# A change to a kernel

A Trainium2 kernel in raw Bass. Each change is traced through the code before it is run; then its result is given, and at the end why.

## The inputs

From the reference program:

~~~python
kernel_name = 'mk_adj_resnorm_d1_adj_r2_423bc6'
~~~

The reference program's inputs, by name, type and shape:

~~~text
x: float32 [16, 512, 384]
adj: float32 [16, 512, 512]
L0_gnn_wq: float32 [384, 384]
L0_gnn_bq: float32 [384]
L0_gnn_wk: float32 [384, 384]
L0_gnn_bk: float32 [384]
L0_gnn_wv: float32 [384, 384]
L0_gnn_bv: float32 [384]
L0_gnn_wo: float32 [384, 384]
L0_gnn_bo: float32 [384]
L0_gnn_w1: float32 [384, 1536]
L0_gnn_b1: float32 [1536]
L0_gnn_w2: float32 [1536, 384]
L0_gnn_b2: float32 [384]
L0_gnn_alpha1: float32 [384]
L0_gnn_gamma1: float32 [384]
L0_gnn_alpha2: float32 [384]
L0_gnn_gamma2: float32 [384]
~~~

## The kernel

This version passes the check below. Parts that the changes do not touch are left out, as marked.

~~~python
from contextlib import ExitStack
import concourse.bass as bass
from concourse import mybir
FP32 = mybir.dt.float32
FP32R = mybir.dt.float32r
ALU = mybir.AluOpType
ACT = mybir.ActivationFunctionType
P = 128
B, N, D = 16, 512, 384
H = 8
DH = D // H
F = 1536
TT = N // P
KT = D // P
JT = F // P
LAST = B - 1
EPS_RMS = 1e-6
EPS_LN = 1e-5
BIG = 3.0e38
DMA = 16
def pieces_of_head(h):
    out, f, end = [], h * DH, (h + 1) * DH
    while f < end:
        t = f // P
        n = min(end, (t + 1) * P) - f
        out.append((t, f - t * P, f - h * DH, n))
        f += n
    return out
def heads_of_tile(t):
    return [h for h in range(H) if any(p[0] == t for p in pieces_of_head(h))]
LO = 64
V_COLS = LO + DH
ROWS = 16
assert H * ROWS == P and DH == KT * ROWS and LO == DH + ROWS
CTX_PARTS = V_COLS // ROWS
STACK_DMAS = [2 * len(heads_of_tile(t)) for t in range(KT)]
PAIRS = 2 * H
AHEAD = 3
SIDE = {0: ["k2"], 1: ["v0", "v1"], 2: ["v2", "v3"], 6: ["q0"], 8: ["k0"], 10: ["q1"], 12: ["k1"], 14: ["q2"]}
XT_AT = (2, 3, 4)
PROLOGUE_USES = ["q0", "k0", "q1", "k1", "q2"]
VALUES = ["v0", "v1", "v2", "v3"]
PARTS_HI = {"q": (0, 2), "k": (0,)}
WO_STEPS = ["q0", "k0", "q1", "k1"]
W1_PARTS = 2
W1_COLS = F // W1_PARTS
PROJECTIONS = [f"{kind}{t}" for t in range(KT) for kind in "qk"]
SHARED_USES = [s for p in range(PAIRS) for s in ([f"pv{(p // 2 - 1) % H}"] if p % 2 else []) + SIDE.get(p, [])]
assert len(SHARED_USES) % 2 == 0
def left_out(step, b):
    if not isinstance(b, int):
        return False
    if b == 0 and step in ("pv7", *VALUES):
        return True
    return b == LAST and step in PROLOGUE_USES
def batch_of(step, b):
    if step == "pv7":
        return b - 1
    return b + 1 if step in PROLOGUE_USES else b
def shared_bank(step, prologue=False):
    return (PROLOGUE_USES if prologue else SHARED_USES).index(step) % 2
# ... lines 62 to 71 left out
def steps_of(p, b, kinds):
    return [(s, s[:-1], int(s[-1])) for s in SIDE.get(p, []) if s[:-1] in kinds and not left_out(s, b)]
def pair_at(b, p):
    return b + p // PAIRS, p % PAIRS // 2, p % 2
def pairs_of(b, p):
    if isinstance(b, int) and not 0 <= b + p // PAIRS < B:
        return []
    return [pair_at(b, p)]
def wait_past(eng, sem, value):
    if isinstance(value, int) and value <= 0:
        return
    eng.wait_ge(sem, value)
def wait_apart(eng, sem, value, passed):
    if isinstance(value, int):
        wait_past(eng, sem, value)
    else:
        eng.compute_val(value)
        eng.wait_ge(passed, 1)
        eng.wait_ge(sem, value)
class Shared:
    def __init__(self, nc, stack):
        def sb(name, shape, dt=FP32):
            return stack.enter_context(nc.sbuf_tensor(name, shape, dt))
        def sem(name):
            return stack.enter_context(nc.semaphore(name))
# ... lines 97 to 111 left out
        self.minus_half = sb("minus_half", [P, TT])
        self.bv_c = sb("bv_c", [P, KT])
        self.b1_c = sb("b1_c", [P, JT])
# ... lines 115 to 117 left out
        self.squares = sb("squares", [P, D], mybir.dt.bfloat16)
        self.sum_sq = sb("sum_sq", [P, TT])
        self.mean_sq = sb("mean_sq", [P, TT])
        self.rms = sb("rms", [P, TT])
        self.consts_ready = sem("consts_ready")
# ... lines 123 to 143 left out
    def store_context(self, sp, ctx_dram, b, h):
        sp.wait_ge(self.ctx_staged, H * b + h + 1)
        sp.dma_start(ctx_dram[b, h * ROWS:(h + 1) * ROWS, :, :].rearrange("r k n -> k r n"),
                     self.ctx_stage[0:V_COLS, h % 2, :]).then_inc(self.ctx_stored[h % 2], DMA)
    def load_x1_rows(self, sp, x, b):
        sp.dma_start(self.x1, x[b].rearrange("(t p) d -> p t d", p=P)).then_inc(self.x1_rows_loaded, DMA)
    def load_context(self, sp, ctx_dram, b):
        sp.dma_start(self.ctx_raw[:, :, :], ctx_dram[b]).then_inc(self.ctx_loaded, DMA)
    def invert_sums(self, dve, b, part):
        dve.wait_ge(self.ctx_loaded, DMA * (b + 1))
        wait_past(dve, self.ctx_divided, KT * b)
        cols = slice(part * P, (part + 1) * P)
        self.nc.vector.reciprocal(self.inv_sum[:, cols], self.ctx_raw[:, KT, cols]).then_inc(self.sum_inverted, 1)
    def divide_context(self, pool, b):
        pool.wait_ge(self.ctx_loaded, DMA * (b + 1))
        for k in range(KT):
            pool.tensor_tensor(self.ctx_raw[:, k, :], self.ctx_raw[:, k, :], self.ctx_raw[:, KT + 1 + k, :], ALU.add)\
                .then_inc(self.ctx_added, 1)
        pool.wait_ge(self.sum_inverted, TT * (b + 1))
        for k in range(KT):
            pool.wait_ge(self.ctx_added, KT * b + k + 1)
            pool.tensor_tensor(self.ctx_raw[:, k, :], self.ctx_raw[:, k, :], self.inv_sum[:, :], ALU.mult)\
                .then_inc(self.ctx_divided, 1)
    def context_high(self, act, ctx_hi, b, k):
        act.wait_ge(self.ctx_divided, KT * b + k + 1)
        wait_past(act, self.wo_ready, TT * b)
        self.nc.scalar.activation(ctx_hi[:, k, :], self.ctx_raw[:, k, :], ACT.Identity,
                                  bias=self.bv_c[:, k:k + 1]).then_inc(self.ctx_hi_done, 1)
    def context_low(self, dve, ctx_hi, ctx_lo, b, k):
        dve.wait_ge(self.ctx_hi_done, KT * b + k + 1)
        self.nc.vector.scalar_tensor_tensor(out=ctx_lo[:, k, :], in0=self.ctx_raw[:, k, :],
                                            scalar=self.bv_c[:, k:k + 1], in1=ctx_hi[:, k, :].bitcast(FP32),
                                            op0=ALU.add, op1=ALU.subtract).then_inc(self.ctx_split, 1)
    def add_bo(self, pool, b):
        pool.wait_ge(self.x1_rows_loaded, DMA * (b + 1))
        for t in range(TT):
            pool.tensor_tensor(self.x1[:, t, :], self.x1[:, t, :], self.bo_b[:, :], ALU.add)\
                .then_inc(self.xbo_ready, 1)
    def first_residual(self, dve, bank, b, t):
        dve.wait_ge(self.wo_ready, TT * b + t + 1)
        dve.wait_ge(self.xbo_ready, TT * b + t + 1)
        self.nc.vector.tensor_tensor(self.x1[:, t, :], bank[:, 0:D], self.x1[:, t, :], ALU.add)\
            .then_inc(self.resid1_ready, 1)
    def first_square(self, act, b, t):
        act.wait_ge(self.resid1_ready, TT * b + t + 1)
        wait_past(act, self.squared1, TT * b + t)
        self.nc.scalar.activation(self.squares[:, :], self.x1[:, t, :], ACT.Square,
                                  accum_out=self.sum_sq[:, t:t + 1]).then_inc(self.squared1, 1)
    def first_power(self, pool, b, t):
        wait_apart(pool, self.squared1, TT * b + t + 1, self.consts_ready)
        pool.tensor_scalar(self.mean_sq[:, t:t + 1], self.sum_sq[:, t:t + 1], 1.0 / D, EPS_RMS,
                           ALU.mult, ALU.add).then_inc(self.mean1_ready, 1)
        pool.wait_ge(self.mean1_ready, TT * b + t + 1)
        pool.tensor_tensor(self.rms[:, t:t + 1], self.mean_sq[:, t:t + 1], self.minus_half[:, t:t + 1], ALU.pow)\
            .then_inc(self.rms1_ready, 1)
    def first_scale(self, dve, b, t):
        dve.wait_ge(self.rms1_ready, TT * b + t + 1)
        self.nc.vector.scalar_tensor_tensor(out=self.x1[:, t, :], in0=self.x1[:, t, :], scalar=self.rms[:, t:t + 1],
                                            in1=self.alpha1_b[:, :], op0=ALU.mult, op1=ALU.mult)\
            .then_inc(self.scaled1, 1)
    def add_gamma(self, pool, b, t):
        pool.wait_ge(self.scaled1, TT * b + t + 1)
        pool.tensor_tensor(self.x1[:, t, :], self.x1[:, t, :], self.gamma1_b[:, :], ALU.add)\
            .then_inc(self.x1_ready, 1)
# ... lines 208 to 216 left out
    def transpose_x1(self, pe, banks, b):
        pe.wait_ge(self.x1_ready, TT * (b + 1))
        pe.wait_ge(self.resid1_ready, TT * (b + 1))
        for k in range(KT):
            for t in range(TT):
                last = self.nc.tensor.transpose(banks[k][:, t * P:(t + 1) * P], self.x1[:, t, k * P:(k + 1) * P],
                                                self.ident[:, :])
            last.then_inc(self.x1_transposed, 1)
    def x1T_high(self, act, bank, b, k):
        act.wait_ge(self.x1_transposed, KT * b + k + 1)
        self.nc.scalar.activation(self.in_hi[:, k, :], bank[:, :], ACT.Copy).then_inc(self.x1T_hi_done, 1)
    def x1T_low(self, dve, bank, b, k):
        dve.wait_ge(self.x1T_hi_done, KT * b + k + 1)
        self.nc.vector.tensor_tensor(self.in_lo[:, k, :], bank[:, :], self.in_hi[:, k, :].bitcast(FP32),
                                     ALU.subtract).then_inc(self.x1T_lo_done, 1)
def attention_phase(nc, shared, x, xT, adj, wq, bqT, wk, bkT, wv, bvT, wo, bo, w1, b1T, alpha1, gamma1,
                    ctx_dram):
    ctx = ExitStack()
    with ctx:
        def sb(name, shape, dt=FP32):
            return ctx.enter_context(nc.sbuf_tensor(name, shape, dt))
        def pb(name, shape):
            return ctx.enter_context(nc.psum_tensor(name, shape, FP32))
        def sem(name):
            return ctx.enter_context(nc.semaphore(name))
# ... lines 242 to 270 left out
        consts_ready = shared.consts_ready
# ... lines 272 to 299 left out
        def w1_part(i):
            spare = adj_first[:, 2 * (i % 2):2 * (i % 2) + 2, :].rearrange("p t n -> p (t n)")[:, 0:W1_COLS]
            raw = spare if i in (2, 3) else w1_raw[:, i % 2, :]
            k, cols = i // W1_PARTS, slice(i % W1_PARTS * W1_COLS, (i % W1_PARTS + 1) * W1_COLS)
            return raw, w1[k * P:(k + 1) * P, cols], shared.w1_hi[:, k, cols], shared.w1_lo[:, k, cols]
        x1T_banks = [ps_s[0], ps_s[1], ps_g[shared_bank("q2")]]
        def score_no(b, h, qt):
            return H * TT * b + TT * h + qt + 1
        def ring(h, qt):
            return (TT * h + qt) % 8
        def pair_no(b, h, pair):
            return 2 * H * b + 2 * h + pair + 1
        def proj_at(kind, t):
            return PROJECTIONS.index(f"{kind}{t}")
        def proj_no(b, kind, t):
            return 2 * KT * b + proj_at(kind, t) + 1
        def proj_hi_no(b, kind, t, parts):
            return 3 * KT * b + sum(len(PARTS_HI[s[0]]) for s in PROJECTIONS[:proj_at(kind, t)]) + parts
        def context_at(b, p):
            return pairs_of(b, p - 2) if p % 2 else []
        block = ctx.enter_context(nc.Block())
        @block.sync
        def _(sp):
            def load_xT(b):
                sp.dma_start(xT_raw[:, :, :], xT[b].rearrange("(k p) n -> p k n", p=P)).then_inc(xT_loaded, DMA)
            def load_adj(tile, b, pair, loaded):
                rows = adj[b, 2 * pair * P:2 * (pair + 1) * P, :]
                sp.dma_start(tile, rows.rearrange("(t p) k -> p t k", p=P)).then_inc(loaded, DMA)
            def load_adj_first(b):
                for pair in range(2):
                    load_adj(adj_first[:, 2 * pair:2 * pair + 2, :], b, pair, adj_first_loaded[pair])
            def load_adj_pair(b, pair):
                wait_apart(sp, logits_ready, score_no(b - 1, H - 1, 2 * pair + 1), consts_loaded)
                load_adj(adj_s[:, 2 * pair:2 * pair + 2, :], b, pair, adj_loaded[pair])
# ... lines 334 to 349 left out
            def load_w1(i):
                raw, src, _, _ = w1_part(i)
                sp.dma_start(raw, src).then_inc(w1_loaded[i], DMA)
            def load_ahead():
                for tile, vector in ((shared.bv_c, bvT), (shared.b1_c, b1T), (shared.bo_b, bo.partition_broadcast(P)),
                                     (shared.alpha1_b, alpha1.partition_broadcast(P)),
                                     (shared.gamma1_b, gamma1.partition_broadcast(P))):
                    sp.dma_start(tile[:, :], vector).then_inc(shared.consts_loaded, DMA)
                load_w1(0)
                load_w1(1)
# ... lines 360 to 374 left out
            def batch(b, last=False):
                for p in range(PAIRS):
                    if p == 0 and not last:
                        sp.wait_ge(xT_split, KT * (b + 1))
                        load_xT(b + 1)
                    if p == 1 and not last:
                        wait_apart(sp, logits_ready, score_no(b, 0, TT - 1), consts_loaded)
                        load_adj_first(b + 1)
                    if last:
                        seam(p)
                    if p == 8 and isinstance(b, int) and b == LAST - 1:
                        load_ahead()
                    if p == 3 and isinstance(b, int) and b == LAST - 1:
                        for par in range(2):
                            sp.wait_ge(ctx_stored[par], DMA * H // 2)
                        sp.wait_ge(wo_split, 1)
                        shared.load_context(sp, ctx_dram, 0)
                    if p in (11, 12) and not last:
                        load_adj_pair(b + 1, p - 11)
                    for step, kind, t in steps_of(p - 1, b, "qk"):
                        of = batch_of(step, b)
                        stack_projection(of, kind, t, of - 1)
                    for of, h, _ in context_at(b, p):
                        shared.store_context(sp, ctx_dram, of, h)
# ... lines 399 to 418 left out
        def _(pool):
            def xT_low(b, k):
                wait_apart(pool, xT_hi_done, KT * b + k + 1, consts_ready)
                pool.tensor_tensor(xT_lo[:, k, :], xT_raw[:, k, :], xT_hi[:, k, :].bitcast(FP32),
                                   ALU.subtract).then_inc(xT_split, 1)
            def split_w1(i):
                raw, _, hi, lo = w1_part(i)
                pool.wait_ge(w1_loaded[i], DMA)
                pool.tensor_copy(hi, raw).then_inc(w1_hi_done, 1)
                pool.wait_ge(w1_hi_done, i + 1)
                pool.tensor_tensor(lo, raw, hi.bitcast(FP32), ALU.subtract).then_inc(w1_lo_done, 1)
            def batch(b):
                for p in XT_AT:
                    xT_low(b + 1, p - XT_AT[0])
            def last_batch():
                pool.wait_ge(proj_ready, proj_no(LAST, "k", 2))
                split_w1(0)
                split_w1(1)
                pool.wait_ge(v_ready, TT * B)
                for kind in "qk":
                    pool.wait_ge(stacked[kind][KT - 1], DMA * STACK_DMAS[KT - 1] * B)
                split_w1(2)
                split_w1(3)
                pool.wait_ge(shared.consts_loaded, 5 * DMA)
                shared.add_bo(pool, 0)
                split_w1(4)
                split_w1(5)
                for t in range(TT):
                    shared.first_power(pool, 0, t)
                    if t > 0:
                        shared.add_gamma(pool, 0, t - 1)
                shared.add_gamma(pool, 0, TT - 1)
            pool.memset(v_s[:, :, :, DH:LO].bitcast(FP32), 1.0).then_inc(consts_ready, 1)
            pool.memset(shared.minus_half[:, :], -0.5).then_inc(consts_ready, 1)
            pool.memset(ident[:, :], 0.0).then_inc(consts_ready, 1)
            pool.wait_ge(consts_ready, 3)
            pool.affine_select(out=ident[:, :], in_=ident[:, :], compare_op=ALU.not_equal, fill=1.0,
                               base=0, pattern=[[-1, P]], channel_multiplier=1).then_inc(consts_ready, 1)
            for k in range(KT):
                xT_low(0, k)
            pool.wait_ge(wo_loaded, DMA)
            pool.tensor_copy(shared.wo_hi[:, :, :], wo_raw).then_inc(wo_hi_done, 1)
            pool.wait_ge(wo_hi_done, 1)
            pool.tensor_tensor(shared.wo_lo[:, :, :], wo_raw, shared.wo_hi[:, :, :].bitcast(FP32), ALU.subtract)\
                .then_inc(wo_split, 1)
            batch(0)
            with pool.Fori(1, LAST - 1) as b:
                batch(b)
            batch(LAST - 1)
            shared.divide_context(pool, 0)
            last_batch()
        @block.scalar
        def _(act):
# ... lines 472 to 484 left out
            def xT_high(b, k):
                act.wait_ge(xT_loaded, DMA * (b + 1))
                wait_past(act, v_ready, TT * b)
                nc.scalar.activation(xT_hi[:, k, :], xT_raw[:, k, :], ACT.Copy).then_inc(xT_hi_done, 1)
            def v_hi(b, kt):
                act.wait_ge(v_ready, TT * b + kt + 1)
                wait_past(act, pv_ready, H * b)
                nc.scalar.activation(v_s[:, kt, :, 0:DH],
                                     ps_g[shared_bank(f"v{kt}")][:, 0:D].rearrange("p (h d) -> p h d", h=H),
                                     ACT.Copy)\
                  .then_inc(v_hi_done, 1)
            def exponent(b, h, qt):
                at = ring(h, qt)
                wait_apart(act, logits_ready, score_no(b, h, qt), consts_ready)
                nc.scalar.activation(probs[:, at, :], probs[:, at, :], ACT.Exp, scale=-1.0,
                                     bias=neg_max[:, at:at + 1]).then_inc(exp_done, 1)
            def pT_high(b, h, pair):
                act.wait_ge(transposed, pair_no(b, h, pair))
                wait_past(act, pv_ready, H * b + h - 1)
                nc.scalar.activation(pT_hi[:, h % 2, 2 * pair:2 * pair + 2, :, :],
                                     ps_t[pair][:, :, :].rearrange("p q (k i) -> p q k i", k=TT), ACT.Copy)\
                  .then_inc(pT_hi_done, 1)
            def stage_context(b, h):
                act.wait_ge(pv_ready, H * b + h + 1)
                wait_past(act, ctx_stored[h % 2], DMA * (H // 2 * b + h // 2))
                bank = shared_bank(f"pv{h}")
                nc.scalar.activation(ctx_stage[0:V_COLS, h % 2, :], ps_g[bank][0:V_COLS, :], ACT.Copy)\
                  .then_inc(ctx_staged, 1)
            def seam(p):
                if p == 2:
                    act.wait_ge(shared.consts_loaded, 5 * DMA)
                    act.wait_ge(v_ready, TT * B)
                if p in (2, 3, 4):
                    shared.context_high(act, xT_hi, 0, p - 2)
            def first_square(p):
                for step in SIDE.get(p - 1, []):
                    if step in WO_STEPS:
                        shared.first_square(act, 0, WO_STEPS.index(step))
            def batch(b, last=False):
                for p in range(PAIRS):
                    pT_high(b, p // 2, p % 2)
                    for of, h, pair in pairs_of(b, p + AHEAD):
                        exponent(of, h, 2 * pair)
                        exponent(of, h, 2 * pair + 1)
                    if last:
                        first_square(p)
                    for of, h, _ in context_at(b, p):
                        stage_context(of, h)
                    for step, kind, t in steps_of(p, b, ("v", "q", "k")):
                        if kind == "v":
                            v_hi(b, t)
                        else:
                            project_hi(batch_of(step, b), kind, t, shared_bank(step))
                    if p in XT_AT and not last:
                        xT_high(b + 1, p - XT_AT[0])
                    if last:
                        seam(p)
            for k in range(KT):
                xT_high(0, k)
            act.wait_ge(consts_loaded, 2 * DMA)
            act.wait_ge(consts_ready, 4)
            act.wait_ge(bq_scaled, 1)
            def prologue_hi(step):
                project_hi(0, step[0], int(step[1]), shared_bank(step, prologue=True))
# ... lines 549 to 567 left out
        def _(dve):
            def project_lo(b, kind, t, bank):
                dve.wait_ge(proj_hi, proj_hi_no(b, kind, t, 1))
                bias = bq_c if kind == "q" else bk_c
                nc.vector.scalar_tensor_tensor(out=stage[kind][:, 1, :], in0=ps_g[bank][:, :],
                                               scalar=bias[:, t:t + 1], in1=stage[kind][:, 0, :].bitcast(FP32),
                                               op0=ALU.add, op1=ALU.subtract).then_inc(proj_lo, 1)
            def v_lo(b, kt):
                dve.wait_ge(v_hi_done, TT * b + kt + 1)
                nc.vector.tensor_tensor(v_s[:, kt, :, LO:V_COLS],
                                        ps_g[shared_bank(f"v{kt}")][:, 0:D].rearrange("p (h d) -> p h d", h=H),
                                        v_s[:, kt, :, 0:DH].bitcast(FP32), ALU.subtract).then_inc(v_lo_done, 1)
            def logits(b, h, pair):
                for qt in (2 * pair, 2 * pair + 1):
# ... lines 582 to 584 left out
                    if h == 0:
                        wait_apart(dve, adj_first_loaded[pair], DMA * (b + 1), consts_loaded)
                    elif h == 1:
                        wait_apart(dve, adj_loaded[pair], DMA * (b + 1), consts_loaded)
                    wait_apart(dve, transposed, pair_no(b, h, pair) - 4, consts_loaded)
                    nc.vector.tensor_tensor_reduce(out=probs[:, at, :], in0=ps_s[qt % 2][:, :],
                                                   in1=rows, scale=-1.0, scalar=BIG,
                                                   op0=ALU.add, op1=ALU.min,
                                                   accum_out=neg_max[:, at:at + 1]).then_inc(logits_ready, 1)
            def pT_low(b, h, pair):
                dve.wait_ge(pT_hi_done, pair_no(b, h, pair))
                s = slice(2 * pair, 2 * pair + 2)
                nc.vector.tensor_tensor(pT_lo[:, h % 2, s, :, :].rearrange("p q k i -> p (q k i)"),
                                        ps_t[pair][:, :, :].rearrange("p q n -> p (q n)"),
                                        pT_hi[:, h % 2, s, :, :].rearrange("p q k i -> p (q k i)").bitcast(FP32),
                                        ALU.subtract).then_inc(pT_lo_done, 1)
            def first_norm(p):
                for step in SIDE.get(p - 1, []):
                    if step in WO_STEPS:
                        t = WO_STEPS.index(step)
                        if t == 0:
                            dve.wait_ge(shared.consts_loaded, 5 * DMA)
                        shared.first_residual(dve, ps_g[shared_bank(step)], 0, t)
                        if t > 0:
                            shared.first_scale(dve, 0, t - 1)
                if p == PAIRS - 2:
                    shared.first_scale(dve, 0, TT - 1)
            def seam(p):
                if p == 3:
                    dve.wait_ge(shared.consts_loaded, 5 * DMA)
                if p in (3, 4, 5):
                    shared.context_low(dve, xT_hi, xT_lo, 0, p - 3)
                if p in (10, 12, 15):
                    shared.invert_sums(dve, 1, (10, 12, 15).index(p))
            def batch(b, last=False):
                for p in range(PAIRS):
                    for ahead in pairs_of(b, p + AHEAD):
                        logits(*ahead)
                    for step, kind, t in steps_of(p - 1, b, "qk"):
                        project_lo(batch_of(step, b), kind, t, shared_bank(step))
                    if last:
                        first_norm(p)
                    pT_low(b, p // 2, p % 2)
                    if p in (6, 8, 10, 12) and isinstance(b, int) and b == LAST - 1:
                        shared.invert_sums(dve, 0, (p - 6) // 2)
                    if last:
                        seam(p)
                    for _, _, kt in steps_of(p, b, "v"):
                        v_lo(b, kt)
            wide = probs[:, :, :].rearrange("p a n -> p (a n)")
            steps = 0
            for i, n in enumerate("qkv"):
                w_raw = wide[:, i * KT * D:(i + 1) * KT * D]
                dve.wait_ge(w_loaded[n], DMA)
                if n == "q":
                    nc.vector.tensor_scalar(w_raw, w_raw, DH ** -0.5, None, ALU.mult).then_inc(w_step, 1)
                    steps += 1
                    dve.wait_ge(w_step, steps)
                hi, lo = (w[n][:, :, :].rearrange("p k n -> p (k n)") for w in (w_hi, w_lo))
                nc.vector.tensor_copy(hi, w_raw).then_inc(w_step, 1)
                steps += 1
                dve.wait_ge(w_step, steps)
                nc.vector.tensor_tensor(lo, w_raw, hi.bitcast(FP32), ALU.subtract).then_inc(w_ready[n], 1)
                if n == "k":
                    dve.wait_ge(consts_loaded, 2 * DMA)
                    nc.vector.tensor_scalar(bq_c[:, :], bq_c[:, :], DH ** -0.5, None, ALU.mult)\
                        .then_inc(bq_scaled, 1)
            dve.wait_ge(bq_scaled, 1)
            dve.wait_ge(w_ready["v"], 1)
            def prologue_lo(step):
                project_lo(0, step[0], int(step[1]), shared_bank(step, prologue=True))
            for step in PROLOGUE_USES[:2]:
                prologue_lo(step)
# ... lines 658 to 672 left out
        def _(pe):
            def wait_for_bank(step, b):
                user, of = use_before(step, b)
                kind, no = user[:-1], int(user[-1])
                if kind == "v":
                    pe.wait_ge(v_lo_done, TT * of + no + 1)
                elif kind == "pv":
                    pe.wait_ge(ctx_staged, H * of + no + 1)
                elif isinstance(of, int) and of == B:
                    pe.wait_ge(shared.resid1_ready, WO_STEPS.index(user) + 1)
                else:
                    pe.wait_ge(proj_lo, proj_no(of, kind, no))
            def three_passes(out, pairs, done, split=None):
                n = 0
                for i, ((a_hi, a_lo), (b_hi, b_lo)) in enumerate(pairs):
                    if split is not None:
                        pe.wait_ge(split, i + 1)
                    for lhsT, rhs in ((a_hi, b_hi), (a_hi, b_lo), (a_lo, b_hi)):
                        last = nc.tensor.matmul(out, lhsT=lhsT, rhs=rhs, start=(n == 0),
                                                stop=(n == 3 * len(pairs) - 1))
                        n += 1
                last.then_inc(done, 1)
            def project(kind, t, bank, first=False):
                cols = slice(t * P, (t + 1) * P)
                three_passes(ps_g[bank][:, :],
                             [((w_hi[kind][:, k, cols], w_lo[kind][:, k, cols]),
                               (xT_hi[:, k, :], xT_lo[:, k, :])) for k in range(KT)], proj_ready,
                             split=xT_split if first else None)
            def project_v(kt):
                toks = slice(kt * P, (kt + 1) * P)
                three_passes(ps_g[shared_bank(f"v{kt}")][:, 0:D],
                             [((xT_hi[:, k, toks], xT_lo[:, k, toks]),
                               (w_hi["v"][:, k, :], w_lo["v"][:, k, :])) for k in range(KT)], v_ready)
# ... lines 706 to 745 left out
            def batch(b, last=False):
                for p in range(PAIRS):
                    for of, h, pair in pairs_of(b, p + AHEAD):
                        scores(of, h, 2 * pair)
                        scores(of, h, 2 * pair + 1)
                    transpose_probs(b, p // 2, p % 2)
                    for of, h, _ in context_at(b, p):
                        wait_for_bank(f"pv{h}", b)
                        attend(of, h)
                    for step, kind, t in steps_of(p, b, ("v", "q", "k")):
                        wait_for_bank(step, b)
                        if kind == "v":
                            project_v(t)
                        else:
                            of = batch_of(step, b)
                            if t == 0 and kind == "q":
                                pe.wait_ge(xT_split, KT * (of + 1))
                            project(kind, t, shared_bank(step))
                    if last:
                        project_out_at(p)
            def prologue_project(i):
                step = PROLOGUE_USES[i]
                pe.wait_ge(w_ready[step[0]], 1)
                if i in (2, 3):
                    pe.wait_ge(v_lo_done, i + 1)
                elif i > 3:
                    pe.wait_ge(proj_lo, i - 1)
                project(step[0], int(step[1]), shared_bank(step, prologue=True), first=i == 0)
            prologue_project(0)
            prologue_project(1)
            pe.wait_ge(consts_ready, 4)
            pe.wait_ge(w_ready["v"], 1)
            for kt in range(TT):
# ... lines 779 to 797 left out
def feed_forward_phase(nc, shared, x, ctx_dram, w2, b2, alpha2, gamma2, out):
    ctx = ExitStack()
    with ctx:
        def sb(name, shape, dt=FP32):
            return ctx.enter_context(nc.sbuf_tensor(name, shape, dt))
        def pb(name, shape):
            return ctx.enter_context(nc.psum_tensor(name, shape, FP32))
        def sem(name):
            return ctx.enter_context(nc.semaphore(name))
        BUFS = 3
        w1_hi, w1_lo = shared.w1_hi, shared.w1_lo
        w2_hi = sb("w2_hi", [P, JT, D], FP32R)
        w2_lo = sb("w2_lo", [P, JT, D], FP32R)
        ctx_hi = sb("ctx_hi", [P, KT, N], FP32R)
        ctx_lo = sb("ctx_lo", [P, KT, N], FP32R)
        x1, x1T_hi, x1T_lo = shared.x1, shared.in_hi, shared.in_lo
        hidden = sb("hidden", [P, BUFS, N])
        h_hi = sb("h_hi", [P, JT, N], FP32R)
        h_lo = sb("h_lo", [P, JT, N], FP32R)
        y = sb("y", [P, TT, D])
        z = sb("z", [P, TT, D])
        w2_raw = sb("w2_raw", [P, TT, D])
        squares = sb("squares2", [P, D], mybir.dt.bfloat16)
        b2_b = sb("b2_b", [P, D])
        alpha2_b = sb("alpha2_b", [P, D])
        gamma2_b = sb("gamma2_b", [P, D])
        b1_c, minus_half = shared.b1_c, shared.minus_half
        sum_sq = sb("sum_sq2", [P, TT])
        mean_sq = sb("mean_sq2", [P, TT])
        rms = sb("rms2", [P, TT])
        stats = sb("stats", [P, TT, 6])
        mean_var = sb("mean_var", [P, TT, 2])
        var_eps = sb("var_eps", [P, TT])
        inv_std = sb("inv_std", [P, TT])
        ps_h = [pb(f"ps_h{i}", [P, N]) for i in range(BUFS)]
        ps_x = [pb(f"ps_x{i}", [P, N]) for i in range(KT)]
        ps_y = [pb(f"ps_y{i}", [P, N]) for i in range(2)]
        chunk_loaded = [sem(f"chunk_loaded{i}") for i in range(3)]
        chunk_hi = sem("chunk_hi")
        chunk_lo = sem("chunk_lo")
        consts_loaded = sem("consts2_loaded")
        consts_ready = shared.consts_ready
        ctx_split, wo_ready, resid1_ready = shared.ctx_split, shared.wo_ready, shared.resid1_ready
        x1_transposed, x1T_lo_done = shared.x1_transposed, shared.x1T_lo_done
        up_ready = sem("up_ready")
        hidden_ready = sem("hidden_ready")
        h_hi_done = sem("h_hi_done")
        h_lo_done = sem("h_lo_done")
        down_ready = sem("down_ready")
        z_rows_loaded = sem("z_rows_loaded")
        xb2_ready = sem("xb2_ready")
        xg_ready = sem("xg_ready")
        resid2_ready = sem("resid2_ready")
        squared2 = sem("squared2")
        mean2_ready = sem("mean2_ready")
        rms2_ready = sem("rms2_ready")
        scaled2 = sem("scaled2")
        summed = sem("summed")
        stats_done = sem("stats_done")
        aggregated = sem("aggregated")
        var_ready = sem("var_ready")
        inv_std_ready = sem("inv_std_ready")
        out_ready = sem("out_ready")
        out_stored = sem("out_stored")
        def flat(a):
            return a.rearrange("p a b -> p (a b)")
        JC = JT // 3
        CHUNKS = []
        for j, buf in zip(range(0, JT, JC), (y, z, w2_raw)):
            CHUNKS.append((flat(buf[:, :, :]), w2[j * P:(j + JC) * P, :].rearrange("(j p) d -> p j d", p=P),
                           flat(w2_hi[:, j:j + JC, :]), flat(w2_lo[:, j:j + JC, :])))
        CHUNK_AT = {2: 0, 7: 1, 10: 2}
        CTX_AT = {4: 0, 5: 1, 6: 2}
        WO_AT = {8: 0, 9: 1, 10: 2, 11: 3}
        block = ctx.enter_context(nc.Block())
        @block.sync
        def _(sp):
            def rows(ap):
                return ap.rearrange("(t p) d -> p t d", p=P)
            def load_chunk(i):
                buf, src, _, _ = CHUNKS[i]
                sp.dma_start(buf.rearrange("p (j d) -> p j d", d=D), src).then_inc(chunk_loaded[i], DMA)
            def load_z_rows(b):
                sp.dma_start(z[:, :, :], rows(x[b])).then_inc(z_rows_loaded, DMA)
            def store(b, t):
                sp.wait_ge(out_ready, TT * b + t + 1)
                sp.dma_start(out[b, t * P:(t + 1) * P, :], z[:, t, :]).then_inc(out_stored, DMA)
            def batch(b, first=False, two_more=True, last=False):
                if two_more and not first:
                    wait_apart(sp, ctx_split, KT * (b + 2), consts_loaded)
                    shared.load_context(sp, ctx_dram, b + 2)
                if not first:
                    for t in (TT - 2, TT - 1):
                        store(b - 1, t)
                    wait_apart(sp, out_stored, DMA * TT * b, consts_loaded)
                    load_z_rows(b)
                if not last:
                    wait_apart(sp, xb2_ready, TT * (b + 1), consts_loaded)
                    wait_apart(sp, x1_transposed, KT * (b + 1), consts_loaded)
                    shared.load_x1_rows(sp, x, b + 1)
                if first:
                    sp.wait_ge(chunk_lo, 2)
                    load_z_rows(b)
                    for par in range(2):
                        sp.wait_ge(shared.ctx_stored[par], DMA * B * H // 2)
                    sp.wait_ge(ctx_split, KT * 2)
                    shared.load_context(sp, ctx_dram, 2)
                for t in (0, 1):
                    store(b, t)
            shared.store_context(sp, ctx_dram, LAST, H - 1)
            for i in range(len(CHUNKS)):
                load_chunk(i)
            for tile, vector in ((b2_b, b2), (alpha2_b, alpha2), (gamma2_b, gamma2)):
                sp.dma_start(tile[:, :], vector.partition_broadcast(P)).then_inc(consts_loaded, DMA)
            batch(0, first=True)
            with sp.Fori(1, LAST - 1) as b:
                batch(b)
            batch(LAST - 1, two_more=False)
            batch(LAST, two_more=False, last=True)
            for t in (TT - 2, TT - 1):
                store(LAST, t)
            sp.wait_ge(out_stored, DMA * TT * B)
        @block.gpsimd
        def _(pool):
            def second_power(b, t):
                wait_apart(pool, squared2, TT * b + t + 1, consts_ready)
                pool.tensor_scalar(mean_sq[:, t:t + 1], sum_sq[:, t:t + 1], 1.0 / D, EPS_RMS,
                                   ALU.mult, ALU.add).then_inc(mean2_ready, 1)
                pool.wait_ge(mean2_ready, TT * b + t + 1)
                pool.tensor_tensor(rms[:, t:t + 1], mean_sq[:, t:t + 1], minus_half[:, t:t + 1], ALU.pow)\
                    .then_inc(rms2_ready, 1)
            def inverse_std(b, t):
                wait_apart(pool, aggregated, TT * b + t + 1, consts_ready)
                pool.tensor_scalar(var_eps[:, t:t + 1], mean_var[:, t, 1:2], EPS_LN, None, ALU.add)\
                    .then_inc(var_ready, 1)
                pool.wait_ge(var_ready, TT * b + t + 1)
                pool.tensor_tensor(inv_std[:, t:t + 1], var_eps[:, t:t + 1], minus_half[:, t:t + 1], ALU.pow)\
                    .then_inc(inv_std_ready, 1)
            def first_norm(b):
                for t in range(TT):
                    shared.first_power(pool, b, t)
                    if t > 0:
                        shared.add_gamma(pool, b, t - 1)
                shared.add_gamma(pool, b, TT - 1)
            def batch(b, first=False, two_more=True, last=False):
                if not first:
                    inverse_std(b - 1, TT - 1)
                if first:
                    shared.divide_context(pool, 1)
                    pool.wait_ge(consts_loaded, 3 * DMA)
                    pool.wait_ge(chunk_lo, 1)
                else:
                    pool.wait_ge(summed, TT * b)
                for t in range(TT):
                    pool.tensor_tensor(y[:, t, :], x1[:, t, :], b2_b[:, :], ALU.add).then_inc(xb2_ready, 1)
                if not last:
                    shared.add_bo(pool, b + 1)
                pool.wait_ge(z_rows_loaded, DMA * (b + 1))
                for t in range(TT):
                    pool.tensor_tensor(z[:, t, :], z[:, t, :], gamma2_b[:, :], ALU.add).then_inc(xg_ready, 1)
                if not last:
                    first_norm(b + 1)
                if two_more:
                    shared.divide_context(pool, b + 2)
                for t in range(TT):
                    second_power(b, t)
                    if t > 0:
                        inverse_std(b, t - 1)
            batch(0, first=True)
            with pool.Fori(1, LAST - 1) as b:
                batch(b)
            batch(LAST - 1, two_more=False)
            batch(LAST, two_more=False, last=True)
            inverse_std(LAST, TT - 1)
        @block.scalar
        def _(act):
            def split_chunk(i):
                act.wait_ge(chunk_loaded[i], DMA)
                nc.scalar.activation(CHUNKS[i][2], CHUNKS[i][0], ACT.Copy).then_inc(chunk_hi, 1)
            def second_square(b, t):
                act.wait_ge(resid2_ready, TT * b + t + 1)
                wait_past(act, squared2, TT * b + t)
                nc.scalar.activation(squares[:, :], y[:, t, :], ACT.Square,
                                     accum_out=sum_sq[:, t:t + 1]).then_inc(squared2, 1)
            def x1T_high(b, k):
                wait_past(act, up_ready, JT * b)
                shared.x1T_high(act, ps_x[k], b, k)
            def batch(b, first=False, two_more=True, last=False):
                for j in range(JT):
                    act.wait_ge(up_ready, JT * b + j + 1)
                    wait_past(act, h_lo_done, JT * b + j + 1 - BUFS)
                    nc.scalar.activation(hidden[:, j % BUFS, :], ps_h[j % BUFS][:, :], ACT.Silu,
                                         bias=b1_c[:, j:j + 1]).then_inc(hidden_ready, 1)
                    if j == 0:
                        wait_past(act, down_ready, TT * b)
                    act.wait_ge(hidden_ready, JT * b + j + 1)
                    nc.scalar.activation(h_hi[:, j, :], hidden[:, j % BUFS, :], ACT.Copy).then_inc(h_hi_done, 1)
                    if first and j in CHUNK_AT:
                        split_chunk(CHUNK_AT[j])
                    if first and j in CTX_AT:
                        shared.context_high(act, ctx_hi, 1, CTX_AT[j])
                    if not last and j - 1 in WO_AT:
                        shared.first_square(act, b + 1, WO_AT[j - 1])
                if not last:
                    shared.first_square(act, b + 1, TT - 1)
                for t in range(TT):
                    second_square(b, t)
                    if t == 1 and not last:
                        for k in range(KT):
                            x1T_high(b + 1, k)
                        if two_more:
                            for k in range(KT):
                                shared.context_high(act, ctx_hi, b + 2, k)
            batch(0, first=True)
            with act.Fori(1, LAST - 1) as b:
                batch(b)
            batch(LAST - 1, two_more=False)
            batch(LAST, two_more=False, last=True)
        @block.vector
        def _(dve):
            def split_chunk(i):
                buf, _, hi, lo = CHUNKS[i]
                dve.wait_ge(chunk_hi, i + 1)
                nc.vector.tensor_tensor(lo, buf, hi.bitcast(FP32), ALU.subtract).then_inc(chunk_lo, 1)
            def first_residual(b, t):
                shared.first_residual(dve, ps_x[t % 2], b, t)
            def second_residual(b, t):
                dve.wait_ge(down_ready, TT * b + t + 1)
                dve.wait_ge(xb2_ready, TT * b + t + 1)
                nc.vector.tensor_tensor(y[:, t, :], ps_y[t % 2][:, 0:D], y[:, t, :], ALU.add)\
                    .then_inc(resid2_ready, 1)
            def second_norm(b, t):
                dve.wait_ge(rms2_ready, TT * b + t + 1)
                nc.vector.scalar_tensor_tensor(out=y[:, t, :], in0=y[:, t, :], scalar=rms[:, t:t + 1],
                                               in1=alpha2_b[:, :], op0=ALU.mult, op1=ALU.mult)\
                    .then_inc(scaled2, 1)
                dve.wait_ge(xg_ready, TT * b + t + 1)
                dve.wait_ge(scaled2, TT * b + t + 1)
                nc.vector.tensor_tensor(z[:, t, :], y[:, t, :], z[:, t, :], ALU.add).then_inc(summed, 1)
                dve.wait_ge(summed, TT * b + t + 1)
                nc.vector.bn_stats(stats[:, t, :], z[:, t, :]).then_inc(stats_done, 1)
                wait_apart(dve, stats_done, TT * b + t + 1, consts_loaded)
                nc.vector.bn_aggr(mean_var[:, t, :], stats[:, t, :]).then_inc(aggregated, 1)
            def finish(b, t):
                dve.wait_ge(inv_std_ready, TT * b + t + 1)
                nc.vector.tensor_scalar(z[:, t, :], z[:, t, :], mean_var[:, t, 0:1], inv_std[:, t:t + 1],
                                        ALU.subtract, ALU.mult).then_inc(out_ready, 1)
            def batch(b, first=False, two_more=True, last=False):
                for j in range(JT):
                    dve.wait_ge(h_hi_done, JT * b + j + 1)
                    nc.vector.tensor_tensor(h_lo[:, j, :], hidden[:, j % BUFS, :], h_hi[:, j, :].bitcast(FP32),
                                            ALU.subtract).then_inc(h_lo_done, 1)
                    if first and j in CHUNK_AT:
                        split_chunk(CHUNK_AT[j])
                    if j == 1 and not first:
                        second_norm(b - 1, TT - 1)
                        finish(b - 1, TT - 2)
                    if j == 3 and not first:
                        finish(b - 1, TT - 1)
                    if first and j == 0:
                        shared.invert_sums(dve, 1, TT - 1)
                    if first and j in CTX_AT:
                        shared.context_low(dve, ctx_hi, ctx_lo, 1, CTX_AT[j])
                    if not last and j - 1 in WO_AT:
                        first_residual(b + 1, WO_AT[j - 1])
                        if WO_AT[j - 1] > 0:
                            shared.first_scale(dve, b + 1, WO_AT[j - 1] - 1)
                if not last:
                    first_residual(b + 1, TT - 1)
                    shared.first_scale(dve, b + 1, TT - 2)
                    shared.first_scale(dve, b + 1, TT - 1)
                if first:
                    dve.wait_ge(consts_loaded, 3 * DMA)
                for t in range(TT):
                    second_residual(b, t)
                    if t == 0 and two_more:
                        for part in range(TT):
                            shared.invert_sums(dve, b + 2, part)
                    if t >= 1:
                        second_norm(b, t - 1)
                    if t >= 2:
                        finish(b, t - 2)
                    if t == 1 and not last:
                        for k in range(KT):
                            shared.x1T_low(dve, ps_x[k], b + 1, k)
                    if t >= 2 and two_more:
                        for k in (0, 1) if t == 2 else (2,):
                            shared.context_low(dve, ctx_hi, ctx_lo, b + 2, k)
            batch(0, first=True)
            with dve.Fori(1, LAST - 1) as b:
                batch(b)
            batch(LAST - 1, two_more=False)
            batch(LAST, two_more=False, last=True)
            second_norm(LAST, TT - 1)
            finish(LAST, TT - 2)
            finish(LAST, TT - 1)
        @block.tensor
        def _(pe):
            def three_passes(out_ps, pairs, done):
                n = 0
                for (a_hi, a_lo), (b_hi, b_lo) in pairs:
                    for lhsT, rhs in ((a_hi, b_hi), (a_hi, b_lo), (a_lo, b_hi)):
                        last = nc.tensor.matmul(out_ps, lhsT=lhsT, rhs=rhs, start=(n == 0),
                                                stop=(n == 3 * len(pairs) - 1))
                        n += 1
                last.then_inc(done, 1)
            def project_out(b, t):
                if t < 2:
                    wait_past(pe, x1T_lo_done, KT * b)
                else:
                    pe.wait_ge(resid1_ready, TT * b + t - 1)
                shared.project_out(ps_x[t % 2], ctx_hi, ctx_lo, t)
            def batch(b, first=False, two_more=True, last=False):
                pe.wait_ge(x1T_lo_done, KT * (b + 1))
                for j in range(JT):
                    wait_past(pe, hidden_ready, JT * b + j + 1 - BUFS)
                    cols = slice(j * P, (j + 1) * P)
                    three_passes(ps_h[j % BUFS][:, :],
                                 [((w1_hi[:, k, cols], w1_lo[:, k, cols]), (x1T_hi[:, k, :], x1T_lo[:, k, :]))
                                  for k in range(KT)], up_ready)
                    if not last and j in WO_AT:
                        if WO_AT[j] == 0:
                            pe.wait_ge(ctx_split, KT * (b + 2))
                        project_out(b + 1, WO_AT[j])
                if first:
                    pe.wait_ge(chunk_lo, len(CHUNKS))
                for t in range(TT):
                    wait_past(pe, resid2_ready, TT * b + t + 1 - 2)
                    toks = slice(t * P, (t + 1) * P)
                    n = 0
                    for j in range(JT):
                        if t == 0:
                            pe.wait_ge(h_lo_done, JT * b + j + 1)
                        for lhsT, rhs in ((h_hi[:, j, toks], w2_hi[:, j, :]), (h_hi[:, j, toks], w2_lo[:, j, :]),
                                          (h_lo[:, j, toks], w2_hi[:, j, :])):
                            end = nc.tensor.matmul(ps_y[t % 2][:, 0:D], lhsT=lhsT, rhs=rhs, start=(n == 0),
                                                   stop=(n == 3 * JT - 1))
                            n += 1
                    end.then_inc(down_ready, 1)
                    if t == 1 and not last:
                        shared.transpose_x1(pe, ps_x, b + 1)
            batch(0, first=True)
            with pe.Fori(1, LAST - 1) as b:
                batch(b)
            batch(LAST - 1, two_more=False)
            batch(LAST, two_more=False, last=True)
def transformer_layer(nc, x, xT, adj, wq, bqT, wk, bkT, wv, bvT, wo, bo, w1, b1T, w2, b2,
                      alpha1, gamma1, alpha2, gamma2, out):
    ctx_dram = nc.dram_tensor("ctx_dram", (B, P, CTX_PARTS, N), FP32, kind="Internal").ap()
    with ExitStack() as stack:
        shared = Shared(nc, stack)
        attention_phase(nc, shared, x, xT, adj, wq, bqT, wk, bkT, wv, bvT, wo, bo, w1, b1T, alpha1, gamma1, ctx_dram)
        feed_forward_phase(nc, shared, x, ctx_dram, w2, b2, alpha2, gamma2, out)
def kernel(x, adj, **layer):
# ... lines 1152 to 1156 left out
    def per_partition(v, tiles):
        return v.reshape(tiles, -1).T
    def by_rows(v):
        heads = v.reshape(H, KT, ROWS, -1)
        return heads.transpose(1, 0, 2, 3).reshape(v.shape)
# ... lines 1162 to 1170 left out
    for name, a in ins:
        arrays[f"in_{name}"] = _np.ascontiguousarray(a)
        args.append(nc.dram_tensor(f"in_{name}", a.shape, mybir.dt.from_np(a.dtype), kind="ExternalInput").ap())
    args.append(nc.dram_tensor("out_0", (B, N, D), FP32, kind="ExternalOutput").ap())
# ... lines 1175 to 1178 left out
~~~

## The check

Each version is built for the chip and then run in the instruction-level simulator with its race detector on. The run must end, and the outputs must be finite and agree with the reference within bounds. A version can fail by a data race, a semaphore race, a deadlock, NaN or inf, wrong values, a read of memory that it has not written, or a refusal by the build. The simulator fills memory that was never written with NaN and refuses most reads of bytes that still belong to an earlier tile. The race detector takes semaphore waits and drains, with what follows from them, as order. Queue order serves between TensorE's matmuls and transposes, except in the row-tile case below; on another engine it does not order a compute instruction's write after an earlier compute instruction's read, whatever the distance. It also counts as data races, when nothing orders them, two engines on one PSUM bank and 32-partition quadrant, reads included; two matmuls from different row tiles of one tiling mode into one bank and quadrant; and two Pool instructions in which different Q7 cores both read or both write the same 16 partitions, the cores being counted from each operand's start partition. A wait on an engine's compute instruction covers its earlier compute instructions. Most reads of SBUF or PSUM bytes last written under another tensor's name are refused, padding included.

## Change 1, to the kernel above

~~~diff
--- before.py
+++ after.py
@@ -821,13 +821,11 @@
         b2_b = sb("b2_b", [P, D])
         alpha2_b = sb("alpha2_b", [P, D])
         gamma2_b = sb("gamma2_b", [P, D])
-        b1_c, minus_half = shared.b1_c, shared.minus_half
-        sum_sq = sb("sum_sq2", [P, TT])
+        b1_c = shared.b1_c
         mean_sq = sb("mean_sq2", [P, TT])
         rms = sb("rms2", [P, TT])
         stats = sb("stats", [P, TT, 6])
         mean_var = sb("mean_var", [P, TT, 2])
-        var_eps = sb("var_eps", [P, TT])
         inv_std = sb("inv_std", [P, TT])
         ps_h = [pb(f"ps_h{i}", [P, N]) for i in range(BUFS)]
         ps_x = [pb(f"ps_x{i}", [P, N]) for i in range(KT)]
@@ -849,13 +847,11 @@
         xg_ready = sem("xg_ready")
         resid2_ready = sem("resid2_ready")
         squared2 = sem("squared2")
-        mean2_ready = sem("mean2_ready")
         rms2_ready = sem("rms2_ready")
         scaled2 = sem("scaled2")
         summed = sem("summed")
         stats_done = sem("stats_done")
         aggregated = sem("aggregated")
-        var_ready = sem("var_ready")
         inv_std_ready = sem("inv_std_ready")
         out_ready = sem("out_ready")
         out_stored = sem("out_stored")
@@ -921,17 +917,11 @@
         def _(pool):
             def second_power(b, t):
                 wait_apart(pool, squared2, TT * b + t + 1, consts_ready)
-                pool.tensor_scalar(mean_sq[:, t:t + 1], sum_sq[:, t:t + 1], 1.0 / D, EPS_RMS,
-                                   ALU.mult, ALU.add).then_inc(mean2_ready, 1)
-                pool.wait_ge(mean2_ready, TT * b + t + 1)
-                pool.tensor_tensor(rms[:, t:t + 1], mean_sq[:, t:t + 1], minus_half[:, t:t + 1], ALU.pow)\
+                pool.tensor_scalar(rms[:, t:t + 1], mean_sq[:, t:t + 1], EPS_RMS, -0.5, ALU.add, ALU.pow)\
                     .then_inc(rms2_ready, 1)
             def inverse_std(b, t):
                 wait_apart(pool, aggregated, TT * b + t + 1, consts_ready)
-                pool.tensor_scalar(var_eps[:, t:t + 1], mean_var[:, t, 1:2], EPS_LN, None, ALU.add)\
-                    .then_inc(var_ready, 1)
-                pool.wait_ge(var_ready, TT * b + t + 1)
-                pool.tensor_tensor(inv_std[:, t:t + 1], var_eps[:, t:t + 1], minus_half[:, t:t + 1], ALU.pow)\
+                pool.tensor_scalar(inv_std[:, t:t + 1], mean_var[:, t, 1:2], EPS_LN, -0.5, ALU.add, ALU.pow)\
                     .then_inc(inv_std_ready, 1)
             def first_norm(b):
                 for t in range(TT):
@@ -961,14 +951,15 @@
                     shared.divide_context(pool, b + 2)
                 for t in range(TT):
                     second_power(b, t)
-                    if t > 0:
+                    if last:
+                        inverse_std(b, t)
+                    elif t > 0:
                         inverse_std(b, t - 1)
             batch(0, first=True)
             with pool.Fori(1, LAST - 1) as b:
                 batch(b)
             batch(LAST - 1, two_more=False)
             batch(LAST, two_more=False, last=True)
-            inverse_std(LAST, TT - 1)
         @block.scalar
         def _(act):
             def split_chunk(i):
@@ -977,8 +968,8 @@
             def second_square(b, t):
                 act.wait_ge(resid2_ready, TT * b + t + 1)
                 wait_past(act, squared2, TT * b + t)
-                nc.scalar.activation(squares[:, :], y[:, t, :], ACT.Square,
-                                     accum_out=sum_sq[:, t:t + 1]).then_inc(squared2, 1)
+                nc.scalar.activation(squares[:, :], y[:, t, :], ACT.Square, scale=D ** -0.5,
+                                     accum_out=mean_sq[:, t:t + 1]).then_inc(squared2, 1)
             def x1T_high(b, k):
                 wait_past(act, up_ready, JT * b)
                 shared.x1T_high(act, ps_x[k], b, k)
@@ -1070,6 +1061,10 @@
                     dve.wait_ge(consts_loaded, 3 * DMA)
                 for t in range(TT):
                     second_residual(b, t)
+                    if last:
+                        second_norm(b, t)
+                        finish(b, t)
+                        continue
                     if t == 0 and two_more:
                         for part in range(TT):
                             shared.invert_sums(dve, b + 2, part)
@@ -1088,9 +1083,6 @@
                 batch(b)
             batch(LAST - 1, two_more=False)
             batch(LAST, two_more=False, last=True)
-            second_norm(LAST, TT - 1)
-            finish(LAST, TT - 2)
-            finish(LAST, TT - 1)
         @block.tensor
         def _(pe):
             def three_passes(out_ps, pairs, done):
~~~

### Trace

**Step 1. The diff by hunk.**
1. Phase-two allocations lose `sum_sq2` and `var_eps`, and the local name `minus_half` goes.
2. Semaphores `mean2_ready` and `var_ready` go.
3. Pool `second_power` and `inverse_std` become one `tensor_scalar` each, reading `mean_sq` or `mean_var` and writing `rms` or `inv_std`. Two self-waits go.
4. Pool batch: with `last`, `inverse_std(b, t)` follows each `second_power(b, t)`, and the trailing call goes.
5. ACT `second_square` gets `scale=D ** -0.5` and accumulates into `mean_sq`.
6. DVE batch: with `last`, residual, norm and finish run per `t`, then `continue`.
7. The three trailing DVE calls go.

**Step 2. Are any removed names still used?** `minus_half` was local to phase two. `first_power` uses `self.minus_half`, whose memset is untouched. `sum_sq`, `var_eps`, `mean2_ready` and `var_ready` have no remaining phase-two user. Both removed tensors were small, and every small tensor after them is written before it is read: `mean_sq` by ACT, `rms` and `inv_std` by Pool, `stats` and `mean_var` by DVE. No space is gained in use.

**Step 3. Arithmetic.** Old: `sum(y*y)/D + EPS_RMS`, then power -0.5. New: each element is `(y * D**-0.5)**2`, since ACTIVATE computes `func(scale * in + bias)`, as the Trainium skill's ScalarE page states; the sum is the mean square. Then `(mean + 1e-6) ** -0.5`. The accumulator takes fp32 results, so the bf16 `squares` output does not degrade it. `inverse_std` gives `(var + 1e-5) ** -0.5` as before. The difference is rounding only.

**Step 4. Are the new operands legal?** `pool.tensor_scalar(rms..., mean_sq..., EPS_RMS, -0.5, ALU.add, ALU.pow)` has SBUF fp32 `[128, 1]` input and output, with two immediates. The passing code has a two-immediate Pool `tensor_scalar` in `first_power` and a Pool `pow` in a `tensor_tensor`. The combination, pow inside `tensor_scalar`, is new. The Trainium skill does not list the operators GPSIMD accepts in this form. No printed line rules it out; it stays a residual risk. `mean_var[:, t, 1:2]` was already read by a Pool `tensor_scalar`. An immediate scale beside `accum_out` on ACT is an ordinary form, with immediate scale used in `exponent`.

**Step 5. What did the removed waits cover?** `mean2_ready` and `var_ready` were Pool waits on itself, so they covered every earlier Pool instruction. First question: does any Pool access rely on that? Take middle trip b = 5.
- `y[:, t, :]` from `x1` reads what Pool's `add_gamma(5, t)` wrote in batch 4. Pool waits `summed >= 20`. The twentieth increment is `second_norm(4, 3)` in DVE batch 5 at j = 1, behind `x1T_low(5, k)`, which waits `x1T_hi_done`. ACT did that after `x1_transposed`, and PE after `x1_ready >= 24`. So `add_gamma(5, *)` is complete.
- The same `y` write against Pool's batch-4 `y` write and the DVE uses: `summed >= 20` covers DVE's `second_residual(4, t)`, which waited `xb2_ready`.
- `add_bo(6)` writes `x1` after Pool's read of it. The load waits `xb2_ready >= 24`, and Pool waits `x1_rows_loaded`. Ordered.
- `z` plus gamma follows `z_rows_loaded`; its load waits `out_stored >= 16 * 20`, whose stores follow DVE `finish`, after `xg_ready`. Ordered.
- `first_power(6, t)` rewrites shared `mean_sq` after the batch-5 `pow` read it. It waits `squared1`, which follows `resid1_ready(6, t)`, and DVE ran `first_scale(5, t)` with its `rms1_ready` wait earlier in the queue. Ordered.
- `divide_context(7)` waits `ctx_loaded`, whose load waits `ctx_split` of context 6, after `ctx_divided`. It keeps its own `ctx_added` waits.

Nothing there needed the removed waits.

**Step 6. `mean_sq`, now written by ACT and read by Pool.** Read after write: Pool waits `squared2 >= TT*b+t+1`. Write after read: ACT's write for (6, 0) waits `resid2_ready >= 25`; DVE issued `second_norm(5, 0)` before that, having waited `rms2_ready >= 21`, which is the increment on the very instruction that reads `mean_sq[:, 0]`. For t = 3, `second_norm(5, 3)` runs at j = 1 of batch 6, before `second_residual(6, 3)`. ACT's own previous writes are covered by its `squared2` wait. At b = 0 there is no earlier writer.

**Step 7. `rms` and `inv_std`, written by Pool and read by DVE.** `rms` at (6, t): Pool's wait on `squared2` reaches through ACT to `resid2_ready(6, t)`, after DVE's read in `second_norm(5, t)`. `inv_std` at (6, t): Pool waits `aggregated >= 25+t`; `finish(5, t)` is earlier in the DVE queue than `bn_aggr(6, t)`, including `finish(5, 3)` at j = 3. Both also order Pool's own earlier write of the column. The single instruction now reads `mean_var` and increments `inv_std_ready`, so DVE's `finish` wait also covers that read before the next `bn_aggr`.

**Step 8. Do successive Pool increments lack a wait between them?** Within a batch `rms2_ready` rises by one instruction per `t`. Only Pool increments it, and the same form is seen on `xb2_ready`, raised four times in a row and waited on per value. Each new increment moreover follows a `squared2` or `aggregated` wait.

**Step 9. Last batch, b = 15, for deadlock.** At t = 0: DVE residual raises `resid2_ready` to 61; ACT raises `squared2` to 61; Pool `second_power` raises `rms2_ready` to 61; DVE norm needs this and `xg_ready >= 61`, raised before the power loop; `aggregated` becomes 61; Pool's `inverse_std(15, 0)` is next in its queue and raises `inv_std_ready` to 61; DVE `finish` then proceeds. At t = 1 DVE needs `down_ready >= 62`; PE for t = 1 waits `resid2_ready >= 60`, met. For t = 2 PE waits 61, met; for t = 3, 62, met. Pool, in the old order, would have delayed inverse 0 behind power 1, which needs residual 1 behind `finish(0)`: a cycle, but the changed Pool branch `if last: inverse_std(b, t)` avoids it. At t = 3 the counts reach 64 for `inv_std_ready` and `out_ready`, so the removed tails are accounted for once each.

**Step 10. Leftovers of batch 14.** Pool's `inverse_std(14, 3)` opens batch 15 and waits `aggregated >= 60`, given by `second_norm(14, 3)` at DVE j = 1. `finish(14, 2)` and `finish(14, 3)` still run at j = 1 and j = 3. `continue` skips only work guarded by `two_more` or `not last`, both false, and the replaced norm and finish calls.

**Step 11. DVE self-dependence in the compact tail.** `second_norm(15, t)` reads `y` right after `second_residual` writes it; `rms2_ready` leads back through Pool and ACT to `resid2_ready(15, t)`, so the write is complete and ACT's read too. `finish` reads `mean_var` right after `bn_aggr`; `inv_std_ready` follows Pool's `aggregated` wait. `z` is overwritten after `bn_stats` read it, ordered by `stats_done`. PSUM: DVE reads `ps_y[t % 2]` while PE fills the other bank, and PE's return waits `resid2_ready`.

**Step 12. Weighing.** No fault was found. The riskiest new access is ACT's accumulation into `mean_sq` against Pool's previous read, closed by `dve.wait_ge(rms2_ready, ...)` ahead of the next `second_residual`. What remains is builder acceptance of pow as the second operator of a Pool `tensor_scalar`. The forecast is a pass.

Verdict before the run: it passes the check (chance of passing: 89 in 100).

### Result

The version was refused by the build.

~~~text
AssertionError: tensor_scalar on nc.gpsimd: op0=add and op1=pow must each be one of bypass, add, subtract, mult, max, min, is_equal, is_gt, is_ge, is_le, is_lt, the Pool engine's TENSOR_SCALAR op set (neuron-cc: NCC_IXCG966 "Instruction engine check failed (Pool)"; a bit-vector op pair is a Vector-engine-only form there, NCC_IBIR766). not_equal and the bit-vector ops run on nc.vector.tensor_scalar; divide, pow, mod and abs_max on neither engine's tensor_scalar
  line 916, in feed_forward_phase: @block.gpsimd
  line 958, in _: batch(0, first=True)
  line 953, in batch: second_power(b, t)
  line 920, in second_power: pool.tensor_scalar(rms[:, t:t + 1], mean_sq[:, t:t + 1], EPS_RMS, -0.5, ALU.add, ALU.pow)\
~~~

## Trying a fix

Step 4 named this as the residual risk. The message refuses `op0=add and op1=pow` in `tensor_scalar` on `nc.gpsimd`, raised at line 920 in `second_power`, reached from lines 953, 958 and 916. The merged `inverse_std` has the same pair. `tensor_tensor` must carry the power.

~~~diff
--- before.py
+++ after.py
@@ -848,4 +848,5 @@
         resid2_ready = sem("resid2_ready")
         squared2 = sem("squared2")
+        mean2_ready = sem("mean2_ready")
         rms2_ready = sem("rms2_ready")
         scaled2 = sem("scaled2")
@@ -853,4 +854,5 @@
         stats_done = sem("stats_done")
         aggregated = sem("aggregated")
+        var_ready = sem("var_ready")
         inv_std_ready = sem("inv_std_ready")
         out_ready = sem("out_ready")
@@ -918,9 +920,15 @@
             def second_power(b, t):
                 wait_apart(pool, squared2, TT * b + t + 1, consts_ready)
-                pool.tensor_scalar(rms[:, t:t + 1], mean_sq[:, t:t + 1], EPS_RMS, -0.5, ALU.add, ALU.pow)\
+                pool.tensor_scalar(rms[:, t:t + 1], mean_sq[:, t:t + 1], EPS_RMS, None, ALU.add)\
+                    .then_inc(mean2_ready, 1)
+                pool.wait_ge(mean2_ready, TT * b + t + 1)
+                pool.tensor_tensor(rms[:, t:t + 1], rms[:, t:t + 1], shared.minus_half[:, t:t + 1], ALU.pow)\
                     .then_inc(rms2_ready, 1)
             def inverse_std(b, t):
                 wait_apart(pool, aggregated, TT * b + t + 1, consts_ready)
-                pool.tensor_scalar(inv_std[:, t:t + 1], mean_var[:, t, 1:2], EPS_LN, -0.5, ALU.add, ALU.pow)\
+                pool.tensor_scalar(inv_std[:, t:t + 1], mean_var[:, t, 1:2], EPS_LN, None, ALU.add)\
+                    .then_inc(var_ready, 1)
+                pool.wait_ge(var_ready, TT * b + t + 1)
+                pool.tensor_tensor(inv_std[:, t:t + 1], inv_std[:, t:t + 1], shared.minus_half[:, t:t + 1], ALU.pow)\
                     .then_inc(inv_std_ready, 1)
             def first_norm(b):
~~~

Both `tensor_scalar` calls now use only `add`, and `pow` stands in the `tensor_tensor` form that `first_power` already uses. The two Pool self-waits order each in-place power after its sum. DVE's earlier reads of `rms` and `inv_std` still precede the `squared2` and `aggregated` counts. No tensor is added; two semaphores return. The scaled square and the compact last batch have not yet run, so a hidden fault there is the remaining risk, judged small. Chance of passing: 93 in 100.

The patched version passed the check.

The pass confirms that `pow` builds in `tensor_tensor` and that the scaled square and the compact last batch hold in the simulator; the patched version was not run on a chip. It cures the refusal. It gives up the merge into one Pool instruction and brings back both self-waits, so the version without them stays untested. The `inverse_std` half was mended unrun: the build had stopped before it.

## Why change 1 failed

Legality belongs to the pair of instruction form and operator on a given engine. On Pool, `pow` may stand in a `tensor_tensor` but not in a `tensor_scalar`; the second half of that rule comes from the build's message, which bars `pow` from the Vector engine's `tensor_scalar` as well. Before the change these lines kept to it: `tensor_scalar` did only the multiply and add, and the power took `minus_half` as a second tensor.

The trace in hindsight. Step 4 went wrong in its weighing. It named the right place, "pow inside `tensor_scalar`, is new", and then left it as "a residual risk" because "No printed line rules it out". It treated two accepted forms as near enough to their combination. Step 12 repeated the doubt but still forecast a pass.

The printed code gave a hint, not a proof: the Pool block fills the constant tile `minus_half` with a memset, `first_power` spends a second instruction and a self-wait on the power, and the old `inverse_std` left the second slot of its `tensor_scalar` as `None`. Code that had a free operator slot and still paid for a tile of -0.5 suggests that `pow` was not accepted there.

The passing run of the patched version bears out the outcome of steps 3, 9, 10 and 11: the scaled square and the last batch's order. It does not test step 5's "Nothing there needed the removed waits", since the patched version has those two self-waits again.

To carry over. When a change moves an operator into another instruction form or onto another engine, check it against the set that this form accepts on this engine; `pow` being accepted in `tensor_tensor` does not carry over. A constant tile kept only to feed a `tensor_tensor` is a sign that the immediate form may be barred.
